# Graph network: gated, mean, relational and weighted neighbour sums with layer normalisation

A Trainium2 kernel in raw Bass, and a series of changes to it. Each change is traced through the code, then its result is given.

The kernel runs one program per engine under `nc.Block()`, and explicit semaphores order the engines. Edges are handled in 816 tiles of 128. The GPSIMD queue gathers table rows, the vector engine builds one-hot matrices, and the tensor engine multiplies the two into the PSUM tensor `acc`, while the scalar engine evaluates sigmoids and evacuates `work`. A flag `spread`, loaded as `far`, selects between two paths: `everywhere`, which spreads each tile over all node blocks, and a path that builds count and weight matrices stripe by stripe, stores them to DRAM and streams them back through five-slot rings. Counters such as `source_sum` and `dense_sum` start ahead by the number of buffers, so that one semaphore serves both data-ready and buffer-free waits.

## The inputs

The reference program's inputs, by name, type and shape:

~~~text
x: float32 [3125, 64]
src: int32 [103125]
dst: int32 [103125]
edge_type_16: int32 [103125]
edge_weight: float32 [103125]
L0_gnn_W_key: float32 [64, 64]
L0_gnn_b_key: float32 [64]
L0_gnn_W_query: float32 [64, 64]
L0_gnn_b_query: float32 [64]
L0_gnn_W_value: float32 [64, 64]
L0_gnn_b_value: float32 [64]
L0_gnn_W_skip: float32 [64, 64]
L0_gnn_b_skip: float32 [64]
L1_gnn_W1_l: float32 [64, 128]
L1_gnn_b1: float32 [128]
L1_gnn_W1_r: float32 [64, 128]
L1_gnn_W2_l: float32 [128, 64]
L1_gnn_b2: float32 [64]
L1_gnn_W2_r: float32 [128, 64]
L2_gnn_weight: float32 [16, 64, 64]
~~~

## The kernel

This version passes the check below. Parts that the changes do not touch are left out, as marked.

~~~python
from contextlib import ExitStack
import concourse.bass as bass
from concourse import mybir
N = 3125
D = 64
HID = 128
E = 103125
R = 16
P = 128
BLOCKS = -(-N // P)
FULL_BLOCKS = N // P
TAIL = N - FULL_BLOCKS * P
NPAD = BLOCKS * P
GROUP = 8
SLOTS = 3
TILES = -(-E // (P * GROUP * SLOTS)) * GROUP * SLOTS
ITERS = TILES // (GROUP * SLOTS)
CHUNKS = -(-TILES // P)
COLS = CHUNKS * P
WINDOW = 2 * P
WINDOWS = (BLOCKS + 1) // 2
BANK = 512
ACC_BANKS = 4
CNT0 = 2 * WINDOWS * D
PER_BANK = BANK // P
TCHUNKS = -(-BLOCKS // PER_BANK)
EPS = 1e-5
PASSES = 7
FAR = 4096.0
STRIPE = 16
STRIPES = P // STRIPE
ALL_STRIPES = BLOCKS * STRIPES
CAP = 6
PAIRS = STRIPE * BLOCKS
RING = 5
ROUNDS = BLOCKS // RING
def build(nc, x, src, dst, etype, weight, w_key, b_key, w_query, b_query, w_value, b_value,
# ... lines 38 to 42 left out
    ALU = mybir.AluOpType
    ACT = mybir.ActivationFunctionType
    AX = mybir.AxisListType
    ctx = ExitStack()
    with ctx:
        def sb(name, shape, dt=f32):
            return ctx.enter_context(nc.sbuf_tensor(name, shape, dt))
        def sem(name):
            return ctx.enter_context(nc.semaphore(name))
        def dram(name, shape, dt=f32):
            return nc.dram_tensor(name, shape, dt, kind="Internal").ap()
# ... lines 54 to 84 left out
        X = sb("X", [P, BLOCKS, D])
        H = sb("H", [P, BLOCKS, D])
# ... lines 87 to 100 left out
        ROWS = SLOTS * GROUP * D
        DESK = BLOCKS * 4 * D
# ... lines 103 to 113 left out
        A = 8 * COLS
        BELOW = ALL_STRIPES + 1
# ... lines 116 to 128 left out
        SPAN = WINDOWS * WINDOW
        A = 0
        BUILD = CAP * PAIRS + CAP * 4 * P + NPAD // 2 + 2 * NPAD
# ... lines 132 to 140 left out
        A = CAP * PAIRS
        low_hot = arena[:, A:A + CAP * 4 * P].bitcast(bf16).rearrange("p (s k m n) -> p s k m n", s=2, k=CAP, m=4)
        A += CAP * 4 * P
        count_strip = arena[:, A:A + NPAD // 2].bitcast(bf16).rearrange("p (b n) -> p b n", n=P)
        A += NPAD // 2
        source_strip = arena[:, A:A + NPAD].rearrange("p (b n) -> p b n", n=P)
        A += NPAD
        light_strip = arena[:, A:A + NPAD]
        count_ring = arena[:, 0:RING * NPAD // 2].bitcast(bf16).rearrange("p (s b n) -> p s b n", s=RING, n=P)
        light_ring = [arena[:, s * NPAD:(s + 1) * NPAD] for s in range(3)] + [desk[:, s * NPAD:(s + 1) * NPAD] for s in range(2)]
        rel_pair = sb("rel_pair", [P, 2, CAP])
        idx_slot = sb("idx_slot", [P, SLOTS, GROUP], i32)
        key_slot = sb("key_slot", [P, SLOTS, GROUP], i32)
        tile_min = sb("tile_min", [P, CHUNKS])
        tile_max = sb("tile_max", [P, CHUNKS])
        row_max = sb("row_max", [P, CHUNKS])
        found = sb("found", [1, 4])
        worst = sb("worst", [1, 1])
        row_i = agg[0:1, :, :].rearrange("a b d -> a (b d)")[:, 0:COLS].bitcast(i32)
        acc = ctx.enter_context(nc.psum_tensor("acc", [P, ACC_BANKS * BANK], f32))
        work = ctx.enter_context(nc.psum_tensor("work", [P, 4, BANK], f32))
        acc_blocks = acc[:, 0:BLOCKS * D].rearrange("p (b d) -> p b d", d=D)
        dense_bank = [work[:, k, :] for k in range(4)] + [acc[:, 0:BANK]]
        edges_in, weights_in, x_in = sem("edges_in"), sem("weights_in"), sem("x_in")
        pool_const, row_const = sem("pool_const"), sem("row_const")
        vec_step = sem("vec_step")
        fields_ready = sem("fields_ready")
        ends_ready = sem("ends_ready")
        edge_turned = sem("edge_turned")
        edge_copied = sem("edge_copied")
        below_ready, below_summed = sem("below_ready"), sem("below_summed")
        ends_stored, ends_loaded = sem("ends_stored"), sem("ends_loaded")
# ... lines 173 to 183 left out
        acc_free = sem("acc_free")
        acc_ready = sem("acc_ready")
        slot_open = [sem(f"slot_open{s}") for s in range(SLOTS)]
        idx_ready = [sem(f"idx_ready{s}") for s in range(SLOTS)]
        gathered = [sem(f"gathered{s}") for s in range(SLOTS)]
        hot_ready = [sem(f"hot_ready{s}") for s in range(SLOTS)]
        gate_in = [sem(f"gate_in{s}") for s in range(SLOTS)]
        gate_out = [sem(f"gate_out{s}") for s in range(SLOTS)]
        rel_ready = sem("rel_ready")
        build_hot = [sem(f"build_hot{s}") for s in range(2)]
        count_sum, count_taken = sem("count_sum"), sem("count_taken")
        source_sum, source_taken = sem("source_sum"), sem("source_taken")
        count_full, count_stored = sem("count_full"), sem("count_stored")
        source_full = sem("source_full")
        light_turned, light_taken = sem("light_turned"), sem("light_taken")
        light_full, light_stored = sem("light_full"), sem("light_stored")
        planes_ready = sem("planes_ready")
        count_in = [sem(f"count_in{s}") for s in range(RING)]
        dense_sum, dense_taken = sem("dense_sum"), sem("dense_taken")
        light_in = [sem(f"light_in{s}") for s in range(RING)]
        light_used = [sem(f"light_used{s}") for s in range(RING)]
        all_idx, all_hot, all_open = sem("all_idx"), sem("all_hot"), sem("all_open")
        all_rows = [sem(f"all_rows{p}") for p in range(PASSES)]
        all_gate_in, all_gate_out = sem("all_gate_in"), sem("all_gate_out")
        slot_taken, store_turn = sem("slot_taken"), sem("store_turn")
        out_stored = sem("out_stored")
        TURNS = ITERS + 1
        EDGE_FIELDS = 4
        FIELD_BANKS = -(-CHUNKS // PER_BANK)
        EDGE_BANKS = EDGE_FIELDS * FIELD_BANKS
        FULL_CHUNKS = E // (P * P)
        MORE = (E - FULL_CHUNKS * P * P) // P
        REST = E - FULL_CHUNKS * P * P - MORE * P
        GATE_BANKS = -(-BLOCKS // 2)
        SAGE1_BANKS = TCHUNKS
        SAGE2_BANKS = -(-BLOCKS // 4)
        REL_BANKS = 2 * BLOCKS
        SHARE = [(0, 1, 2), (3, 4, 5), (6, 7)]
        NEAR = {0: 0, 3: 1}
        block = ctx.enter_context(nc.Block())
        @block.sync
        def _(sp):
# ... lines 226 to 238 left out
            def by_block(tab):
                return tab.rearrange("(b p) d -> p b d", p=P)
            sp.wait_ge(table_ready, 1)
            sp.dma_start(by_block(key_tab), proj[:, :, 0:D]).then_inc(table_stored, 16)
            sp.dma_start(by_block(qv_tab), proj[:, :, D:3 * D]).then_inc(table_stored, 16)
            sp.wait_ge(setup_done, 1)
            far = sp.value_load(spread[0:1, 0:1], min_val=0, max_val=1)
            with sp.If(far == 0):
                sp.sem_inc(count_stored, 16)
                sp.sem_inc(light_stored, 16)
                with sp.Fori(0, BLOCKS) as b:
# ... lines 250 to 252 left out
                                 count_strip.rearrange("p b n -> p (b n)")).then_inc(count_stored, 16)
                    sp.wait_ge(light_full, b + 1)
                    sp.sem_inc(store_turn, 1)
                    sp.dma_start(light_d[bass.ds(b, 1), :, :].rearrange("a p n -> (a p) n"), light_strip).then_inc(light_stored, 16)
                sp.wait_ge(count_stored, 16 * BLOCKS + 16)
                sp.wait_ge(light_stored, 16 * BLOCKS + 16)
                for d in range(2):
                    with sp.Fori(0, ROUNDS) as r:
                        for s in range(RING):
                            sp.wait_ge(dense_sum, r * RING + (d * BLOCKS + s + 1))
                            sp.sem_inc(store_turn, 1)
                            sp.dma_start(count_ring[:, s, :, :].rearrange("p b n -> p (b n)"),
                                         count_d[bass.ds(r * RING + s, 1), :, :].rearrange("a p n -> (a p) n")).then_inc(count_in[s], 16)
            with sp.Else():
                sp.wait_ge(node_tab_ready, 1)
                sp.dma_start(by_block(node_tab[1]), H[:, :, :]).then_inc(node_tab_stored, 16)
                sp.wait_ge(node_tab_ready, 2)
                sp.dma_start(by_block(node_tab[2]), own[:, :, 0:D]).then_inc(node_tab_stored, 16)
            before = GATE_BANKS + SAGE1_BANKS + SAGE2_BANKS
            for b in range(BLOCKS):
                sp.wait_ge(product_copied, before + 2 * b + 2)
                sp.dma_start(rel_tab[b * P * R:(b + 1) * P * R, :].rearrange("(p r) d -> p (r d)", r=R),
                             rel_out[:, b % 4, :]).then_inc(rel_stored[b % 4], 16)
            with sp.If(far == 0):
                sp.wait_ge(acc_ready, 4)
                for d in range(3):
                    with sp.Fori(0, ROUNDS) as r:
                        for s in range(RING):
                            sp.wait_ge(light_used[s], r + (d * ROUNDS + 1))
                            sp.sem_inc(store_turn, 1)
                            sp.dma_start(light_ring[s], light_d[bass.ds(r * RING + s, 1), :, :].rearrange("a p n -> (a p) n")).then_inc(light_in[s], 16)
            with sp.Else():
                for k, (p, ready) in enumerate(((4, H), (5, agg), (6, agg))):
                    sp.wait_ge(node_tab_ready, 3 + k)
                    sp.dma_start(by_block(node_tab[p]), ready[:, :, :]).then_inc(node_tab_stored, 16)
            sp.wait_ge(table_ready, 2)
            sp.dma_start(out[0:FULL_BLOCKS * P, :].rearrange("(b p) d -> p b d", p=P),
                         X[:, 0:FULL_BLOCKS, :]).then_inc(out_stored, 16)
# ... lines 291 to 293 left out
        def _(pool):
# ... lines 295 to 305 left out
            for to, step in ((stripe0[:, :], STRIPE), (pair0[:, :], PAIRS), (iota_w[:, :], 1), (iota_h[:, :], 1), (iota_f, 1)):
                pool.iota(to, pattern=[[step, to.shape[1]]], base=0, channel_multiplier=0,
                          allow_small_or_imprecise_dtypes=True).then_inc(pool_const, 1)
            pool.wait_ge(setup_done, 1)
            far = pool.value_load(spread[0:1, 0:1], min_val=0, max_val=1)
            def gather(to, tab, idx, done):
                pool.indirect_dma_start(to, None, tab, bass.IndirectOffsetOnAxis(ap=idx, axis=0)).then_inc(done, 16)
            def near(p):
                q = NEAR[p]
                with pool.Fori(0, ITERS) as i:
                    for s in range(SLOTS):
                        pool.wait_ge(idx_ready[s], i + (q * TURNS + 1))
                        pool.wait_ge(slot_open[s], i + (q * TURNS + 1))
                        pool.sem_inc(slot_taken, 1)
                        for j in range(GROUP):
                            if p == 0:
                                gather(qv_rows[:, s, j, :], qv_tab, idx_slot[:, s, j:j + 1], gathered[s])
                                gather(key_rows[:, s, j, :], key_tab, key_slot[:, s, j:j + 1], gathered[s])
                            else:
                                gather(rows[:, s, j, :], rel_tab, idx_slot[:, s, j:j + 1], gathered[s])
            def everywhere(p):
                tab = (qv_tab, node_tab[1], node_tab[2], rel_tab, node_tab[4], node_tab[5], node_tab[6])[p]
                if p not in (0, 3):
                    pool.wait_ge(node_tab_stored, 16 * (1, 2, 3, 4, 5)[p - 1 if p < 3 else p - 2])
                with pool.Fori(0, TILES) as t:
                    pool.wait_ge(all_idx, t + (p * TILES + 1))
                    pool.sem_inc(slot_taken, 1)
                    gather((qv_rows if p == 0 else rows)[:, 0, 0, :], tab, idx_slot[:, 0, 0:1], all_rows[p])
                    if p == 0:
                        gather(key_rows[:, 0, 0, :], key_tab, key_slot[:, 0, 0:1], all_rows[p])
# ... lines 336 to 349 left out
        def _(vec):
            n = 0
            def done(last):
                nonlocal n
                last.then_inc(vec_step, 1)
                n += 1
                vec.wait_ge(vec_step, n)
# ... lines 357 to 377 left out
            for field in (dst_col, to_col, rel_col[:, :], w_col):
                for c in range(FIELD_BANKS):
                    vec.wait_ge(edge_turned, m + 1)
                    size = min(PER_BANK, CHUNKS - PER_BANK * c) * P
                    vec.tensor_copy(field[:, c * BANK:c * BANK + size], work[:, m % 3, 0:size]).then_inc(edge_copied, 1)
                    m += 1
            vec.wait_ge(edge_turned, m + 1)
            vec.tensor_copy(ends_t, work[0:CHUNKS, m % 3, 0:2 * P].rearrange("p (k q) -> p k q", k=2)).then_inc(edge_copied, 1)
            m += 1
            vec.wait_ge(edge_copied, m)
# ... lines 388 to 401 left out
            for c in range(2):
                vec.wait_ge(edge_turned, m + 1)
                vec.tensor_scalar(first_i[:, c * COLS // 2:(c + 1) * COLS // 2], work[:, m % 3, 0:COLS // 2],
                                  float(N - 1), None, ALU.min).then_inc(edge_copied, 1)
                m += 1
            vec.wait_ge(edge_copied, m)
# ... lines 408 to 421 left out
            done(vec.tensor_reduce(found[:, 2:3], check_row, AX.X, ALU.max))
            vec.wait_ge(below_summed, 1)
            sums = work[0:1, 3, 0:2 * BELOW].rearrange("a (k g) -> a k g", k=2)
            done(vec.tensor_copy(n_below[0:1, :, :], sums))
            vec.tensor_copy(first_tile[:, :], n_below[0:1, 0, 0:ALL_STRIPES])
            done(vec.tensor_tensor(check_row[:, 0:ALL_STRIPES], n_below[0:1, 1, 1:BELOW], n_below[0:1, 0, 0:ALL_STRIPES], ALU.subtract))
            done(vec.tensor_scalar(check_row[:, 0:ALL_STRIPES], check_row[:, 0:ALL_STRIPES], -float(CAP), None, ALU.add))
            done(vec.tensor_reduce(found[:, 3:4], check_row[:, 0:ALL_STRIPES], AX.X, ALU.max))
            done(vec.tensor_reduce(worst[:, :], found[:, :], AX.X, ALU.max))
            vec.tensor_scalar(spread[:, :], worst[:, :], -1e9, None, ALU.is_gt).then_inc(setup_done, 1)
            vec.wait_ge(setup_done, 1)
            far = vec.value_load(spread[0:1, 0:1], min_val=0, max_val=1)
            wide = [P, BLOCKS, D]
            def layernorm(nth):
                done(vec.tensor_reduce(row_sum[:, :], X[:, :, :], AX.X, ALU.add))
                done(vec.tensor_scalar(mean[:, :], row_sum[:, :], 1.0 / D, None, ALU.mult))
                done(vec.tensor_tensor(dev[:, :, :], X[:, :, :], mean[:, :].unsqueeze(2).to_broadcast(wide), ALU.subtract))
                done(vec.tensor_tensor(sq[:, :, :], dev[:, :, :], dev[:, :, :], ALU.mult))
                done(vec.tensor_reduce(sq_sum[:, :], sq[:, :, :], AX.X, ALU.add))
                vec.tensor_scalar(var[:, :], sq_sum[:, :], 1.0 / D, EPS, ALU.mult, ALU.add).then_inc(var_ready, 1)
                vec.wait_ge(std_ready, nth)
                done(vec.reciprocal(rstd[:, :], std[:, :]))
                done(vec.tensor_tensor(dev[:, :, :], dev[:, :, :], rstd[:, :].unsqueeze(2).to_broadcast(wide), ALU.mult))
            def split(of):
                done(vec.tensor_copy(planes[:, :, 0, :], of))
                done(vec.tensor_tensor(dev[:, :, :], of, planes[:, :, 0, :], ALU.subtract))
                done(vec.tensor_copy(planes[:, :, 1, :], dev[:, :, :]))
                done(vec.tensor_tensor(sq[:, :, :], dev[:, :, :], planes[:, :, 1, :], ALU.subtract))
                vec.tensor_copy(planes[:, :, 2, :], sq[:, :, :]).then_inc(planes_ready, 1)
            def build_stripe(b, k):
                g = b * STRIPES + k
                t = vec.value_load(first_tile[0:1, bass.ds(g, 1)], min_val=0, max_val=COLS - CAP)
                vec.wait_ge(source_sum, b * STRIPES + (k + 1))
                vec.tensor_scalar(rel_pair[:, k % 2, :], pair_col[:, bass.ds(t, CAP)], pair0[:, bass.ds(g, 1)], None,
                                  ALU.subtract).then_inc(rel_ready, 1)
                for c in range(CAP):
                    low = low_col[:, bass.ds(t + c, 1)]
                    vec.tensor_scalar(low_hot[:, k % 2, c, 0, :], iota_h[:, 0:P], low, None, ALU.is_equal)
                    for m in range(3):
                        vec.tensor_scalar(low_hot[:, k % 2, c, 1 + m, :], iota_h[:, 0:P], low, w_plane[m][:, bass.ds(t + c, 1)],
                                          ALU.is_equal, ALU.mult)
                vec.wait_ge(rel_ready, b * STRIPES + (k + 1))
                for c in range(CAP):
                    last = vec.tensor_scalar(pair_hot[:, k % 2, c, :], iota_h[:, :], rel_pair[:, k % 2, c:c + 1], None, ALU.is_equal)
                last.then_inc(build_hot[k % 2], 1)
            def near(p):
                q = NEAR[p]
                idx = rel_col if p == 3 else src_col
                ROWS16 = 16 * GROUP * (2 if p == 0 else 1)
                before = q * 2 * ITERS * 16 * GROUP
                def indices(s, t):
                    if p == 0:
                        vec.tensor_copy(key_slot[:, s, :], key_col[:, bass.ds(t, GROUP)])
                    vec.tensor_copy(idx_slot[:, s, :], idx[:, bass.ds(t, GROUP)]).then_inc(idx_ready[s], 1)
                def iteration(i, build):
                    for s in range(SLOTS):
                        vec.wait_ge(slot_open[s], i + (q * TURNS + 1))
                        for j in range(GROUP):
                            t = i * (SLOTS * GROUP) + (s * GROUP + j)
                            last = vec.tensor_scalar(hot[:, s, j, :], iota_w[:, :], dst_loc[:, bass.ds(t, 1)], None, ALU.is_equal)
                        if p:
                            last.then_inc(hot_ready[s], 1)
                        vec.wait_ge(gathered[s], i * ROWS16 + (before + ROWS16))
                        indices(s, i * (SLOTS * GROUP) + (SLOTS * GROUP + s * GROUP))
                        if p == 0:
                            vec.tensor_tensor(key_rows[:, s, :, :], key_rows[:, s, :, :],
                                              qv_rows[:, s, :, 0:D], ALU.add).then_inc(gate_in[s], 1)
                        if build:
                            for k in SHARE[s]:
                                build_stripe(i, k)
                        if p == 0:
                            vec.wait_ge(gate_out[s], i + 1)
                            vec.tensor_tensor(rows[:, s, :, :], key_rows[:, s, :, :],
                                              qv_rows[:, s, :, D:2 * D], ALU.mult).then_inc(hot_ready[s], 1)
                for s in range(SLOTS):
                    indices(s, s * GROUP)
                if p == 0:
                    with vec.Fori(0, BLOCKS) as i:
                        iteration(i, True)
                    with vec.Fori(BLOCKS, ITERS) as i:
                        iteration(i, False)
                else:
                    with vec.Fori(0, ITERS) as i:
                        iteration(i, False)
            def everywhere(p):
                idx = rel_col if p == 3 else key_col if p >= 4 else src_col
                to = to_col if p >= 4 else dst_col
                with vec.Fori(0, TILES) as t:
                    vec.wait_ge(all_open, t + (p * (TILES + 1) + 1))
                    if p == 0:
                        vec.tensor_copy(key_slot[:, 0, 0:1], key_col[:, bass.ds(t, 1)])
                    vec.tensor_copy(idx_slot[:, 0, 0:1], idx[:, bass.ds(t, 1)]).then_inc(all_idx, 1)
                    last = vec.tensor_scalar(wide_hot, iota_f, to[:, bass.ds(t, 1)],
                                             w_col[:, bass.ds(t, 1)] if p >= 4 else 1.0, ALU.is_equal, ALU.mult)
# ... lines 516 to 519 left out
                        vec.tensor_tensor(key_rows[:, 0, 0, :], key_rows[:, 0, 0, :],
                                          qv_rows[:, 0, 0, 0:D], ALU.add).then_inc(all_gate_in, 1)
                        vec.wait_ge(all_gate_out, t + 1)
                        vec.tensor_tensor(rows[:, 0, 0, :], key_rows[:, 0, 0, :],
                                          qv_rows[:, 0, 0, D:2 * D], ALU.mult).then_inc(all_hot, 1)
            def means(d):
                with vec.If(far == 0):
                    with vec.Fori(0, ROUNDS) as r:
                        for s in range(RING):
                            vec.wait_ge(dense_sum, r * RING + (d * BLOCKS + s + 1 + RING))
                            vec.tensor_reduce(agg[:, bass.ds(r * RING + s, 1), :].rearrange("p a f -> p (a f)"),
                                              dense_bank[s][:, 0:3 * D].rearrange("p (k f) -> p f k", k=3),
                                              AX.X, ALU.add).then_inc(dense_taken, 1)
                    vec.wait_ge(dense_taken, (d + 1) * BLOCKS + RING)
                    vec.tensor_tensor(agg[:, :, :], agg[:, :, :], rdeg[:, :].unsqueeze(2).to_broadcast(wide), ALU.mult).then_inc(acc_free, 1)
                with vec.Else():
                    everywhere(1 + d)
                    vec.wait_ge(acc_ready, 2 + d)
                    vec.tensor_tensor(agg[:, :, :], acc_blocks, rdeg[:, :].unsqueeze(2).to_broadcast(wide), ALU.mult).then_inc(acc_free, 1)
            vec.wait_ge(x_in, 32)
            layernorm(1)
            vec.tensor_scalar(H[:, :, :], dev[:, :, :], 0.0, None, ALU.max).then_inc(node_ready, 1)
            vec.wait_ge(product_copied, GATE_BANKS)
            done(vec.tensor_tensor(X[:, :, :], X[:, :, :], proj[:, :, 3 * D:4 * D], ALU.add))
# ... lines 544 to 548 left out
            vec.sem_inc(dense_taken, RING)
            vec.wait_ge(acc_ready, 1)
            vec.tensor_scalar(degree[:, :], acc[:, CNT0:CNT0 + BLOCKS], 1.0, None, ALU.max)
            done(vec.tensor_tensor(X[:, :, :], X[:, :, :], acc_blocks, ALU.add))
            vec.reciprocal(rdeg[:, :], degree[:, :]).then_inc(acc_free, 1)
            vec.wait_ge(acc_free, 1)
            layernorm(2)
            vec.wait_ge(turned, TCHUNKS)
            vec.tensor_scalar(H[:, :, :], dev[:, :, :], 0.0, None, ALU.max).then_inc(node_ready, 1)
            vec.wait_ge(node_ready, 2)
            vec.sem_inc(node_tab_ready, 1)
# ... lines 560 to 563 left out
            split(own[:, :, 0:D])
            vec.wait_ge(turned, 3 * TCHUNKS)
            means(1)
            vec.wait_ge(acc_free, 3)
# ... lines 568 to 570 left out
            layernorm(3)
            vec.tensor_scalar(H[:, :, :], dev[:, :, :], 0.0, None, ALU.max).then_inc(node_ready, 1)
            for k in range(4):
                vec.wait_ge(rel_stored[k], 16 * len(range(k, BLOCKS, 4)))
            with vec.If(far == 0):
                near(3)
            with vec.Else():
                everywhere(3)
            vec.wait_ge(acc_ready, 4)
            done(vec.tensor_tensor(X[:, :, :], X[:, :, :], acc_blocks, ALU.add))
            layernorm(4)
# ... lines 582 to 586 left out
            for d in range(3):
                with vec.If(far == 0):
                    vec.wait_ge(acc_ready, 5 + d)
                with vec.Else():
                    everywhere(4 + d)
                    vec.wait_ge(acc_ready, 5 + d)
                if d < 2:
                    done(vec.tensor_copy(agg[:, :, :], acc_blocks))
# ... lines 595 to 601 left out
        def _(act):
# ... lines 603 to 616 left out
            act.dma_start(rel_sb[:, :, :], w_rel.rearrange("r i o -> i r o")).then_inc(weights_in, 16)
            act.wait_ge(setup_done, 1)
            far = act.value_load(spread[0:1, 0:1], min_val=0, max_val=1)
            def root(nth):
                act.wait_ge(var_ready, nth)
                act.activation(std[:, :], var[:, :], ACT.Sqrt).then_inc(std_ready, 1)
            def take_turned(nth, to):
                for c in range(TCHUNKS):
                    size = min(PER_BANK, BLOCKS - PER_BANK * c) * P
                    act.wait_ge(turned, nth * TCHUNKS + c + 1)
                    act.activation(to[0:D, c * BANK:c * BANK + size], work[0:D, c % 4, 0:size], ACT.Copy).then_inc(turned_copied, 1)
            def take_stripe(b, k):
                at = slice(k * STRIPE, (k + 1) * STRIPE)
                if k == 0:
                    act.wait_ge(count_stored, b * 16 + 16)
                act.wait_ge(count_sum, b * STRIPES + (k + 1))
                last = act.activation(count_strip[:, :, at], work[:, 0, 0:PAIRS].rearrange("p (n b) -> p b n", n=STRIPE), ACT.Copy)
                last.then_inc(count_taken, 1)
                act.wait_ge(source_sum, b * STRIPES + (k + 3))
                act.activation(source_strip[:, :, at], work[:, 1, 0:PAIRS].rearrange("p (n b) -> p b n", n=STRIPE),
                               ACT.Copy).then_inc(source_taken, 1)
            root(1)
            take_turned(0, hT)
            for c in range(GATE_BANKS):
                k = min(2, BLOCKS - 2 * c)
                act.wait_ge(product, c + 1)
                act.activation(proj[:, 2 * c:2 * c + k, :], work[:, c % 4, 0:k * 4 * D].rearrange("p (b n) -> p b n", b=k),
                               ACT.Copy).then_inc(product_copied, 1)
            act.wait_ge(product_copied, GATE_BANKS)
            act.sem_inc(table_ready, 1)
            with act.If(far == 0):
# ... lines 648 to 650 left out
                def iteration(i, build):
                    for s in range(SLOTS):
                        act.wait_ge(gate_in[s], i + 1)
                        act.activation(key_rows[:, s, :, :], key_rows[:, s, :, :], ACT.Sigmoid).then_inc(gate_out[s], 1)
                        if build:
                            for k in SHARE[s]:
                                take_stripe(i, k)
                    if build:
                        act.wait_ge(count_taken, i * STRIPES + (STRIPES + 1))
                        act.sem_inc(count_full, 1)
                        act.wait_ge(source_taken, i * STRIPES + (STRIPES + 1))
                        act.sem_inc(source_full, 1)
                        act.wait_ge(light_stored, i * 16 + 16)
                        for c in range(TCHUNKS):
                            size = min(PER_BANK, BLOCKS - PER_BANK * c) * P
                            act.wait_ge(light_turned, i * TCHUNKS + (c + 1))
                            act.activation(light_strip[:, c * BANK:c * BANK + size], work[:, 2 + c % 2, 0:size], ACT.Copy).then_inc(light_taken, 1)
                        act.wait_ge(light_taken, i * TCHUNKS + (TCHUNKS + 1))
                        act.sem_inc(light_full, 1)
                with act.Fori(0, BLOCKS) as i:
# ... lines 671 to 704 left out
        def _(pe):
# ... lines 706 to 709 left out
            for field in (dst_f, src_f, rel_f, w_raw):
# ... lines 711 to 717 left out
                if m == 2 * FIELD_BANKS:
                    pe.wait_ge(below_ready, 2)
                    pe.matmul(work[0:1, 3, 0:2 * BELOW], ones[:, 0:1], n_below.rearrange("p k g -> p (k g)"), start=True, stop=True).then_inc(below_summed, 1)
            pe.wait_ge(edge_copied, m - 2)
            pe.wait_ge(ends_ready, 1)
            pe.transpose(work[0:CHUNKS, m % 3, 0:P], tile_min[:, :], ident[:, :])
            pe.transpose(work[0:CHUNKS, m % 3, P:2 * P], tile_max[:, :], ident[:, :]).then_inc(edge_turned, 1)
            m += 1
            pe.wait_ge(ends_loaded, 16)
            for c in range(2):
                pe.wait_ge(edge_copied, m - 2)
                pe.matmul(work[:, m % 3, 0:COLS // 2], ones[0:1, :], ends_row[:, 0, c * COLS // 2:(c + 1) * COLS // 2], start=True, stop=True).then_inc(edge_turned, 1)
                m += 1
            pe.wait_ge(edge_copied, m)
            pe.wait_ge(setup_done, 1)
            far = pe.value_load(spread[0:1, 0:1], min_val=0, max_val=1)
            def turn(nth, of):
                for c in range(TCHUNKS):
                    if c >= 4:
                        pe.wait_ge(turned_copied, nth * TCHUNKS + c - 3)
                    for j in range(min(PER_BANK, BLOCKS - PER_BANK * c)):
                        last = pe.transpose(work[0:D, c % 4, j * P:(j + 1) * P], of[:, PER_BANK * c + j, :], ident[:, :])
                    last.then_inc(turned, 1)
            def add(lhs, rhs, at):
                return pe.matmul(acc[:, at], lhs, rhs, start=False, stop=True, skip_group_check=True)
            def zero():
                for k in range(ACC_BANKS):
                    last = pe.matmul(acc[:, k * BANK:(k + 1) * BANK], zeros[:, 0:P], zeros[:, :], start=True, stop=True, skip_group_check=True)
                return last
            def finish():
                add(zeros[:, 0:P], zeros[:, 0:1], slice(ACC_BANKS * BANK - 1, ACC_BANKS * BANK)).then_inc(acc_ready, 1)
            def build_stripe(b, k):
                pe.wait_ge(build_hot[k % 2], b * (STRIPES // 2) + (k // 2 + 1))
                pe.wait_ge(count_taken, b * STRIPES + (k + 1))
                for c in range(CAP):
                    last = pe.matmul(work[:, 0, 0:PAIRS], low_hot[:, k % 2, c, 0, :], pair_hot[:, k % 2, c, :],
                                     start=c == 0, stop=c == CAP - 1)
                last.then_inc(count_sum, 1)
                pe.wait_ge(source_taken, b * STRIPES + (k + 1))
                for c in range(CAP):
                    for m in range(3):
                        last = pe.matmul(work[:, 1, 0:PAIRS], low_hot[:, k % 2, c, 1 + m, :], pair_hot[:, k % 2, c, :],
                                         start=c + m == 0, stop=c == CAP - 1 and m == 2)
                last.then_inc(source_sum, 1)
            def near(p):
                q = NEAR[p]
                zero().then_inc(slot_open[0], 1)
                for s in range(1, SLOTS):
                    pe.sem_inc(slot_open[s], 1)
                def iteration(i, build):
                    for s in range(SLOTS):
                        if build:
                            for k in SHARE[s]:
                                build_stripe(i, k)
                        pe.wait_ge(hot_ready[s], i + (q * ITERS + 1))
                        if p:
                            pe.wait_ge(gathered[s], i * (16 * GROUP) + (2 * ITERS + 1) * 16 * GROUP)
                        for j in range(GROUP):
                            t = i * (SLOTS * GROUP) + (s * GROUP + j)
                            b = pe.value_load(block_row[0:1, bass.ds(t, 1)], min_val=0, max_val=BLOCKS - 1)
                            for h in range(2):
                                lhs = hot[:, s, j, h * P:(h + 1) * P]
                                last = add(lhs, rows[:, s, j, :], bass.ds(b * D + h * D, D))
                                if p == 0:
                                    last = add(lhs, ones[:, 0:1], bass.ds(b + (CNT0 + h), 1))
                        last.then_inc(slot_open[s], 1)
                    if build:
                        pe.wait_ge(source_full, i + 1)
                        for c in range(TCHUNKS):
                            if c != 1:
                                pe.wait_ge(light_taken, i * TCHUNKS + max(c, 1))
                            for j in range(min(PER_BANK, BLOCKS - PER_BANK * c)):
                                last = pe.transpose(work[:, 2 + c % 2, j * P:(j + 1) * P], source_strip[:, PER_BANK * c + j, :], ident[:, :])
                            last.then_inc(light_turned, 1)
                if p == 0:
                    pe.sem_inc(source_sum, 2)
                    pe.sem_inc(dense_sum, RING)
                    with pe.Fori(0, BLOCKS) as i:
                        iteration(i, True)
                    with pe.Fori(BLOCKS, ITERS) as i:
                        iteration(i, False)
                else:
                    with pe.Fori(0, ITERS) as i:
                        iteration(i, False)
                finish()
            def everywhere(p):
# ... lines 804 to 807 left out
                        pe.wait_ge(all_rows[p], t * 16 + 16)
                    for b in range(2 * WINDOWS):
                        lhs = wide_hot[:, b * P:(b + 1) * P]
                        last = add(lhs, rows[:, 0, 0, :], slice(b * D, (b + 1) * D))
                        if p == 0:
                            last = add(lhs, ones[:, 0:1], slice(CNT0 + b, CNT0 + b + 1))
                    last.then_inc(all_open, 1)
                finish()
            def counts(d):
                pe.wait_ge(planes_ready, d + 1)
                with pe.Fori(0, ROUNDS) as r:
                    for s in range(RING):
                        pe.wait_ge(count_in[s], r * 16 + (d * ROUNDS * 16 + 16))
                        pe.wait_ge(dense_taken, r * RING + (d * BLOCKS + s + 1))
                        for h in range(BLOCKS):
                            last = pe.matmul(dense_bank[s][:, 0:3 * D], count_ring[:, s, h, :],
                                             planes[:, h, :, :].rearrange("p k f -> p (k f)"), start=h == 0, stop=h == BLOCKS - 1)
                        last.then_inc(dense_sum, 1)
                finish()
            def lights(d):
                cur = H if d == 0 else agg
                zero()
                if d == 0:
                    for s in range(RING):
                        pe.sem_inc(light_used[s], 1)
                with pe.Fori(0, ROUNDS) as r:
                    for s in range(RING):
                        pe.wait_ge(light_in[s], r * 16 + (d * ROUNDS * 16 + 16))
                        for b in range(BLOCKS):
                            last = add(light_ring[s][:, b * P:(b + 1) * P],
                                       cur[:, bass.ds(r * RING + s, 1), :].rearrange("p a f -> p (a f)"), slice(b * D, (b + 1) * D))
                        last.then_inc(light_used[s], 1)
                finish()
            pe.wait_ge(weights_in, 15 * 16)
            pe.wait_ge(node_ready, 1)
            turn(0, H)
            pe.wait_ge(turned_copied, TCHUNKS)
            for c in range(GATE_BANKS):
                if c >= 4:
# ... lines 847 to 857 left out
            turn(1, H)
            pe.wait_ge(turned_copied, 2 * TCHUNKS)
            pe.wait_ge(acc_free, 1)
            with pe.If(far == 0):
# ... lines 862 to 865 left out
            turn(2, agg)
            pe.wait_ge(turned_copied, 3 * TCHUNKS)
            before = GATE_BANKS
            for c in range(SAGE1_BANKS):
# ... lines 870 to 872 left out
                pe.matmul(work[:, c % 4, 0:size], w1l_sb[:, :], mT[:, c * BANK:c * BANK + size], start=True, stop=False)
                pe.matmul(work[:, c % 4, 0:size], w1r_sb[:, :], hT[0:D, c * BANK:c * BANK + size], start=False, stop=True).then_inc(product, 1)
            before += SAGE1_BANKS
            pe.wait_ge(product_copied, before)
# ... lines 877 to 913 left out
_INS = ['x', 'src', 'dst', 'edge_type_16', 'edge_weight', 'L0_gnn_W_key', 'L0_gnn_b_key', 'L0_gnn_W_query', 'L0_gnn_b_query',
        'L0_gnn_W_value', 'L0_gnn_b_value', 'L0_gnn_W_skip', 'L0_gnn_b_skip', 'L1_gnn_W1_l', 'L1_gnn_b1', 'L1_gnn_W1_r',
        'L1_gnn_W2_l', 'L1_gnn_b2', 'L1_gnn_W2_r', 'L2_gnn_weight']
def kernel(**inputs):
# ... lines 918 to 923 left out
    for name in _INS:
        a = _np.ascontiguousarray(inputs[name])
        arrays[f"in_{name}_dram"] = a
        args.append(nc.dram_tensor(f"in_{name}_dram", a.shape, _mybir.dt.from_np(a.dtype), kind="ExternalInput").ap())
    args.append(nc.dram_tensor("out_0_dram", (N, D), _mybir.dt.float32, kind="ExternalOutput").ap())
# ... lines 929 to 932 left out
~~~

## The check

Each version is built for the chip and then run in the instruction-level simulator with its race detector on. The run must end, and the outputs must be finite and agree with the reference within bounds. A version can fail by a data race (a PSUM bank conflict among them), a semaphore race, a deadlock, NaN or inf, wrong values, a read of memory that it has not written, or a refusal by the build. The simulator fills memory that was never written with NaN and refuses most reads of bytes that still belong to an earlier tile.

## Change 1, to the kernel above

~~~diff
--- before.py
+++ after.py
@@ -191,6 +191,7 @@
         gate_out = [sem(f"gate_out{s}") for s in range(SLOTS)]
         rel_ready = sem("rel_ready")
         build_hot = [sem(f"build_hot{s}") for s in range(2)]
+        build_used = [sem(f"build_used{s}") for s in range(2)]
         count_sum, count_taken = sem("count_sum"), sem("count_taken")
         source_sum, source_taken = sem("source_sum"), sem("source_taken")
         count_full, count_stored = sem("count_full"), sem("count_stored")
@@ -199,6 +200,7 @@
         light_full, light_stored = sem("light_full"), sem("light_stored")
         planes_ready = sem("planes_ready")
         count_in = [sem(f"count_in{s}") for s in range(RING)]
+        count_used = [sem(f"count_used{s}") for s in range(RING)]
         dense_sum, dense_taken = sem("dense_sum"), sem("dense_taken")
         light_in = [sem(f"light_in{s}") for s in range(RING)]
         light_used = [sem(f"light_used{s}") for s in range(RING)]
@@ -259,7 +261,7 @@
                 for d in range(2):
                     with sp.Fori(0, ROUNDS) as r:
                         for s in range(RING):
-                            sp.wait_ge(dense_sum, r * RING + (d * BLOCKS + s + 1))
+                            sp.wait_ge(count_used[s], r + (d * ROUNDS + 1))
                             sp.sem_inc(store_turn, 1)
                             sp.dma_start(count_ring[:, s, :, :].rearrange("p b n -> p (b n)"),
                                          count_d[bass.ds(r * RING + s, 1), :, :].rearrange("a p n -> (a p) n")).then_inc(count_in[s], 16)
@@ -428,7 +430,7 @@
             done(vec.tensor_scalar(check_row[:, 0:ALL_STRIPES], check_row[:, 0:ALL_STRIPES], -float(CAP), None, ALU.add))
             done(vec.tensor_reduce(found[:, 3:4], check_row[:, 0:ALL_STRIPES], AX.X, ALU.max))
             done(vec.tensor_reduce(worst[:, :], found[:, :], AX.X, ALU.max))
-            vec.tensor_scalar(spread[:, :], worst[:, :], -1e9, None, ALU.is_gt).then_inc(setup_done, 1)
+            vec.tensor_scalar(spread[:, :], worst[:, :], 0.0, None, ALU.is_gt).then_inc(setup_done, 1)
             vec.wait_ge(setup_done, 1)
             far = vec.value_load(spread[0:1, 0:1], min_val=0, max_val=1)
             wide = [P, BLOCKS, D]
@@ -450,8 +452,8 @@
                 vec.tensor_copy(planes[:, :, 2, :], sq[:, :, :]).then_inc(planes_ready, 1)
             def build_stripe(b, k):
                 g = b * STRIPES + k
-                t = vec.value_load(first_tile[0:1, bass.ds(g, 1)], min_val=0, max_val=COLS - CAP)
-                vec.wait_ge(source_sum, b * STRIPES + (k + 1))
+                t = vec.value_load(first_tile[0:1, bass.ds(g, 1)], min_val=0, max_val=COLS - P)
+                vec.wait_ge(build_used[k % 2], b * (STRIPES // 2) + (k // 2 + 1))
                 vec.tensor_scalar(rel_pair[:, k % 2, :], pair_col[:, bass.ds(t, CAP)], pair0[:, bass.ds(g, 1)], None,
                                   ALU.subtract).then_inc(rel_ready, 1)
                 for c in range(CAP):
@@ -526,7 +528,7 @@
                 with vec.If(far == 0):
                     with vec.Fori(0, ROUNDS) as r:
                         for s in range(RING):
-                            vec.wait_ge(dense_sum, r * RING + (d * BLOCKS + s + 1 + RING))
+                            vec.wait_ge(dense_sum, r * RING + (d * BLOCKS + s + 1))
                             vec.tensor_reduce(agg[:, bass.ds(r * RING + s, 1), :].rearrange("p a f -> p (a f)"),
                                               dense_bank[s][:, 0:3 * D].rearrange("p (k f) -> p f k", k=3),
                                               AX.X, ALU.add).then_inc(dense_taken, 1)
@@ -632,7 +634,7 @@
                 act.wait_ge(count_sum, b * STRIPES + (k + 1))
                 last = act.activation(count_strip[:, :, at], work[:, 0, 0:PAIRS].rearrange("p (n b) -> p b n", n=STRIPE), ACT.Copy)
                 last.then_inc(count_taken, 1)
-                act.wait_ge(source_sum, b * STRIPES + (k + 3))
+                act.wait_ge(source_sum, b * STRIPES + (k + 1))
                 act.activation(source_strip[:, :, at], work[:, 1, 0:PAIRS].rearrange("p (n b) -> p b n", n=STRIPE),
                                ACT.Copy).then_inc(source_taken, 1)
             root(1)
@@ -759,6 +761,7 @@
                         last = pe.matmul(work[:, 1, 0:PAIRS], low_hot[:, k % 2, c, 1 + m, :], pair_hot[:, k % 2, c, :],
                                          start=c + m == 0, stop=c == CAP - 1 and m == 2)
                 last.then_inc(source_sum, 1)
+                pe.sem_inc(build_used[k % 2], 1)
             def near(p):
                 q = NEAR[p]
                 zero().then_inc(slot_open[0], 1)
@@ -790,8 +793,8 @@
                                 last = pe.transpose(work[:, 2 + c % 2, j * P:(j + 1) * P], source_strip[:, PER_BANK * c + j, :], ident[:, :])
                             last.then_inc(light_turned, 1)
                 if p == 0:
-                    pe.sem_inc(source_sum, 2)
-                    pe.sem_inc(dense_sum, RING)
+                    for k in range(2):
+                        pe.sem_inc(build_used[k], 1)
                     with pe.Fori(0, BLOCKS) as i:
                         iteration(i, True)
                     with pe.Fori(BLOCKS, ITERS) as i:
@@ -814,6 +817,9 @@
                     last.then_inc(all_open, 1)
                 finish()
             def counts(d):
+                if d == 0:
+                    for s in range(RING):
+                        pe.sem_inc(count_used[s], 1)
                 pe.wait_ge(planes_ready, d + 1)
                 with pe.Fori(0, ROUNDS) as r:
                     for s in range(RING):
@@ -823,6 +829,7 @@
                             last = pe.matmul(dense_bank[s][:, 0:3 * D], count_ring[:, s, h, :],
                                              planes[:, h, :, :].rearrange("p k f -> p (k f)"), start=h == 0, stop=h == BLOCKS - 1)
                         last.then_inc(dense_sum, 1)
+                        pe.sem_inc(count_used[s], 1)
                 finish()
             def lights(d):
                 cur = H if d == 0 else agg
~~~

The change replaces early increments of `source_sum` and `dense_sum` with new semaphores `build_used` and `count_used`, sets the `spread` threshold to 0.0, and bounds `first_tile` loads by `COLS - P`. Two things are to be checked: whether `build_used` and `count_used` rise only after the matmuls have finished reading `low_hot`, `pair_hot` and `count_ring`, and whether every loaded `first_tile` value lies within `COLS - P`.

`low_hot` and `pair_hot` have two slots, chosen by `k % 2`. For stripe 0 the tensor engine reads slot 0 in 6 count and 18 source matmuls; the last carries `last.then_inc(source_sum, 1)`, and `pe.sem_inc(build_used[k % 2], 1)` follows as an instruction of its own. When `worst` is at most 0.0 this path runs, and the vector engine rewrites slot 0 for stripe 2 once `build_used[0]` reads 2, the starting 1 plus that increment.

The Trainium skill ("PSUM — Partial Sum Buffer") says that a sequencer instruction waits for earlier ones to be dispatched, not completed. Stripes 0, 1 and 2 are built back to back under `SHARE[0]`, with no wait on a matmul of stripe 0. The rewrite of `low_hot` is therefore unordered against the count matmuls' reads.

`count_used` has the same fault, but `counts` runs after this pass. The bound `COLS - P` is 768; with `CAP` of 6, tiles from 774 on would belong to no stripe, yet the edges fill 806. That concerns the last tiles, whereas the race comes at stripe 2.

Verdict: it fails with a data race.

Result: the version failed with a data race.

~~~text
RaceCondition: Single-core race (core 0)
WRITE(arena) without proper synchronization with prior op READ(arena) which is PE instruction #88, but this WRITE is only synchronized with PE instructions through #87.
Prior Instruction I-3687 :  PE Matmult wait:S[count_taken]>=R[PE_tmp_3684] out=[dt.float32@work_set:[[2048, 128], [1, 400]]] in=[dt.bfloat16@arena_set:[[26944, 128], [1, 400]], dt.bfloat16@arena_set+4800:[[26944, 128], [1, 128]]] start_tensor_calc=True stop_tensor_calc=False tile_size=(128, 128) tile_position=(0, 0) 
[cut]
~~~

## Change 2, to the kernel above

~~~diff
--- before.py
+++ after.py
@@ -191,6 +191,7 @@
         gate_out = [sem(f"gate_out{s}") for s in range(SLOTS)]
         rel_ready = sem("rel_ready")
         build_hot = [sem(f"build_hot{s}") for s in range(2)]
+        build_used = [sem(f"build_used{s}") for s in range(2)]
         count_sum, count_taken = sem("count_sum"), sem("count_taken")
         source_sum, source_taken = sem("source_sum"), sem("source_taken")
         count_full, count_stored = sem("count_full"), sem("count_stored")
@@ -199,6 +200,7 @@
         light_full, light_stored = sem("light_full"), sem("light_stored")
         planes_ready = sem("planes_ready")
         count_in = [sem(f"count_in{s}") for s in range(RING)]
+        count_used = [sem(f"count_used{s}") for s in range(RING)]
         dense_sum, dense_taken = sem("dense_sum"), sem("dense_taken")
         light_in = [sem(f"light_in{s}") for s in range(RING)]
         light_used = [sem(f"light_used{s}") for s in range(RING)]
@@ -259,7 +261,7 @@
                 for d in range(2):
                     with sp.Fori(0, ROUNDS) as r:
                         for s in range(RING):
-                            sp.wait_ge(dense_sum, r * RING + (d * BLOCKS + s + 1))
+                            sp.wait_ge(count_used[s], r + (d * ROUNDS + 1))
                             sp.sem_inc(store_turn, 1)
                             sp.dma_start(count_ring[:, s, :, :].rearrange("p b n -> p (b n)"),
                                          count_d[bass.ds(r * RING + s, 1), :, :].rearrange("a p n -> (a p) n")).then_inc(count_in[s], 16)
@@ -428,7 +430,7 @@
             done(vec.tensor_scalar(check_row[:, 0:ALL_STRIPES], check_row[:, 0:ALL_STRIPES], -float(CAP), None, ALU.add))
             done(vec.tensor_reduce(found[:, 3:4], check_row[:, 0:ALL_STRIPES], AX.X, ALU.max))
             done(vec.tensor_reduce(worst[:, :], found[:, :], AX.X, ALU.max))
-            vec.tensor_scalar(spread[:, :], worst[:, :], -1e9, None, ALU.is_gt).then_inc(setup_done, 1)
+            vec.tensor_scalar(spread[:, :], worst[:, :], 0.0, None, ALU.is_gt).then_inc(setup_done, 1)
             vec.wait_ge(setup_done, 1)
             far = vec.value_load(spread[0:1, 0:1], min_val=0, max_val=1)
             wide = [P, BLOCKS, D]
@@ -450,8 +452,8 @@
                 vec.tensor_copy(planes[:, :, 2, :], sq[:, :, :]).then_inc(planes_ready, 1)
             def build_stripe(b, k):
                 g = b * STRIPES + k
-                t = vec.value_load(first_tile[0:1, bass.ds(g, 1)], min_val=0, max_val=COLS - CAP)
-                vec.wait_ge(source_sum, b * STRIPES + (k + 1))
+                t = vec.value_load(first_tile[0:1, bass.ds(g, 1)], min_val=0, max_val=COLS - P)
+                vec.wait_ge(build_used[k % 2], b * (STRIPES // 2) + (k // 2 + 1))
                 vec.tensor_scalar(rel_pair[:, k % 2, :], pair_col[:, bass.ds(t, CAP)], pair0[:, bass.ds(g, 1)], None,
                                   ALU.subtract).then_inc(rel_ready, 1)
                 for c in range(CAP):
@@ -526,7 +528,7 @@
                 with vec.If(far == 0):
                     with vec.Fori(0, ROUNDS) as r:
                         for s in range(RING):
-                            vec.wait_ge(dense_sum, r * RING + (d * BLOCKS + s + 1 + RING))
+                            vec.wait_ge(dense_sum, r * RING + (d * BLOCKS + s + 1))
                             vec.tensor_reduce(agg[:, bass.ds(r * RING + s, 1), :].rearrange("p a f -> p (a f)"),
                                               dense_bank[s][:, 0:3 * D].rearrange("p (k f) -> p f k", k=3),
                                               AX.X, ALU.add).then_inc(dense_taken, 1)
@@ -759,6 +761,7 @@
                         last = pe.matmul(work[:, 1, 0:PAIRS], low_hot[:, k % 2, c, 1 + m, :], pair_hot[:, k % 2, c, :],
                                          start=c + m == 0, stop=c == CAP - 1 and m == 2)
                 last.then_inc(source_sum, 1)
+                pe.sem_inc(build_used[k % 2], 1)
             def near(p):
                 q = NEAR[p]
                 zero().then_inc(slot_open[0], 1)
@@ -790,8 +793,8 @@
                                 last = pe.transpose(work[:, 2 + c % 2, j * P:(j + 1) * P], source_strip[:, PER_BANK * c + j, :], ident[:, :])
                             last.then_inc(light_turned, 1)
                 if p == 0:
-                    pe.sem_inc(source_sum, 2)
-                    pe.sem_inc(dense_sum, RING)
+                    for k in range(2):
+                        pe.sem_inc(build_used[k], 1)
                     with pe.Fori(0, BLOCKS) as i:
                         iteration(i, True)
                     with pe.Fori(BLOCKS, ITERS) as i:
@@ -814,6 +817,9 @@
                     last.then_inc(all_open, 1)
                 finish()
             def counts(d):
+                if d == 0:
+                    for s in range(RING):
+                        pe.sem_inc(count_used[s], 1)
                 pe.wait_ge(planes_ready, d + 1)
                 with pe.Fori(0, ROUNDS) as r:
                     for s in range(RING):
@@ -823,6 +829,7 @@
                             last = pe.matmul(dense_bank[s][:, 0:3 * D], count_ring[:, s, h, :],
                                              planes[:, h, :, :].rearrange("p k f -> p (k f)"), start=h == 0, stop=h == BLOCKS - 1)
                         last.then_inc(dense_sum, 1)
+                        pe.sem_inc(count_used[s], 1)
                 finish()
             def lights(d):
                 cur = H if d == 0 else agg
~~~

The change moves buffer release to new semaphores `build_used` and `count_used`, drops the early increments of `source_sum` and `dense_sum`, and sets the `spread` threshold to 0.0. Two things are to be checked: whether `build_used` and `count_used` rise only after the matmuls have read their buffers, and whether the `source_sum` count awaited in `take_stripe` is reached by the increments that remain.

Slot 0 of `low_hot` is read by stripe 0's 24 matmuls and rewritten by the vector engine for stripe 2. The rewrite waits for `build_used[0]` at 2: one from the start, one from `pe.sem_inc(build_used[k % 2], 1)`. A `sem_inc` runs on the sequencer, which waits only until earlier matmuls are dispatched; completion is signalled by `last.then_inc(source_sum, 1)`, which the vector engine no longer awaits. The value 2 can stand while stripe 0's matmuls are still reading, so the write to `low_hot` races with them. `count_used` is raised the same way, in a later phase.

`take_stripe` still has `act.wait_ge(source_sum, b * STRIPES + (k + 3))`, which is 3 for stripe 0. The starting two are gone, so stripe 0 brings 1. The source matmuls of stripe 1 wait for `source_taken` at 2, which comes only from the activation behind that wait: scalar waits for tensor, tensor for scalar. This is a deadlock too, but the vector engine's stripe 2 needs only `build_used[0]`, so the race is met before everything stalls.

Verdict: it fails with a data race.

Result: the version failed with a data race.

~~~text
RaceCondition: Single-core race (core 0)
WRITE(arena) without proper synchronization with prior op READ(arena) which is PE instruction #88, but this WRITE is only synchronized with PE instructions through #87.
Prior Instruction I-3689 :  PE Matmult wait:S[count_taken]>=R[PE_tmp_3686] out=[dt.float32@work_set:[[2048, 128], [1, 400]]] in=[dt.bfloat16@arena_set:[[26944, 128], [1, 400]], dt.bfloat16@arena_set+4800:[[26944, 128], [1, 128]]] start_tensor_calc=True stop_tensor_calc=False tile_size=(128, 128) tile_position=(0, 0) 
[cut]
~~~

## Change 3, to the kernel above

This one passes the check and is taken as given; later changes start from it.

~~~diff
--- before.py
+++ after.py
@@ -278,6 +278,8 @@
                 for d in range(3):
                     with sp.Fori(0, ROUNDS) as r:
                         for s in range(RING):
+                            if d == 0 and s == 3:
+                                sp.wait_ge(acc_ready, 4)
                             sp.wait_ge(light_used[s], r + (d * ROUNDS + 1))
                             sp.sem_inc(store_turn, 1)
                             sp.dma_start(light_ring[s], light_d[bass.ds(r * RING + s, 1), :, :].rearrange("a p n -> (a p) n")).then_inc(light_in[s], 16)
@@ -428,7 +430,7 @@
             done(vec.tensor_scalar(check_row[:, 0:ALL_STRIPES], check_row[:, 0:ALL_STRIPES], -float(CAP), None, ALU.add))
             done(vec.tensor_reduce(found[:, 3:4], check_row[:, 0:ALL_STRIPES], AX.X, ALU.max))
             done(vec.tensor_reduce(worst[:, :], found[:, :], AX.X, ALU.max))
-            vec.tensor_scalar(spread[:, :], worst[:, :], -1e9, None, ALU.is_gt).then_inc(setup_done, 1)
+            vec.tensor_scalar(spread[:, :], worst[:, :], 0.0, None, ALU.is_gt).then_inc(setup_done, 1)
             vec.wait_ge(setup_done, 1)
             far = vec.value_load(spread[0:1, 0:1], min_val=0, max_val=1)
             wide = [P, BLOCKS, D]
~~~

## Change 4, on top of change 3

~~~diff
--- before.py
+++ after.py
@@ -148,7 +148,7 @@
         light_strip = arena[:, A:A + NPAD]
         count_ring = arena[:, 0:RING * NPAD // 2].bitcast(bf16).rearrange("p (s b n) -> p s b n", s=RING, n=P)
         light_ring = [arena[:, s * NPAD:(s + 1) * NPAD] for s in range(3)] + [desk[:, s * NPAD:(s + 1) * NPAD] for s in range(2)]
-        rel_pair = sb("rel_pair", [P, 2, CAP])
+        rel_pair = sb("rel_pair", [P, CAP])
         idx_slot = sb("idx_slot", [P, SLOTS, GROUP], i32)
         key_slot = sb("key_slot", [P, SLOTS, GROUP], i32)
         tile_min = sb("tile_min", [P, CHUNKS])
@@ -156,7 +156,7 @@
         row_max = sb("row_max", [P, CHUNKS])
         found = sb("found", [1, 4])
         worst = sb("worst", [1, 1])
-        row_i = agg[0:1, :, :].rearrange("a b d -> a (b d)")[:, 0:COLS].bitcast(i32)
+        row_i = sb("row_i", [1, COLS], i32)
         acc = ctx.enter_context(nc.psum_tensor("acc", [P, ACC_BANKS * BANK], f32))
         work = ctx.enter_context(nc.psum_tensor("work", [P, 4, BANK], f32))
         acc_blocks = acc[:, 0:BLOCKS * D].rearrange("p (b d) -> p b d", d=D)
@@ -191,6 +191,7 @@
         gate_out = [sem(f"gate_out{s}") for s in range(SLOTS)]
         rel_ready = sem("rel_ready")
         build_hot = [sem(f"build_hot{s}") for s in range(2)]
+        build_used = [sem(f"build_used{s}") for s in range(2)]
         count_sum, count_taken = sem("count_sum"), sem("count_taken")
         source_sum, source_taken = sem("source_sum"), sem("source_taken")
         count_full, count_stored = sem("count_full"), sem("count_stored")
@@ -199,6 +200,7 @@
         light_full, light_stored = sem("light_full"), sem("light_stored")
         planes_ready = sem("planes_ready")
         count_in = [sem(f"count_in{s}") for s in range(RING)]
+        count_used = [sem(f"count_used{s}") for s in range(RING)]
         dense_sum, dense_taken = sem("dense_sum"), sem("dense_taken")
         light_in = [sem(f"light_in{s}") for s in range(RING)]
         light_used = [sem(f"light_used{s}") for s in range(RING)]
@@ -259,7 +261,7 @@
                 for d in range(2):
                     with sp.Fori(0, ROUNDS) as r:
                         for s in range(RING):
-                            sp.wait_ge(dense_sum, r * RING + (d * BLOCKS + s + 1))
+                            sp.wait_ge(count_used[s], r + (d * ROUNDS + 1))
                             sp.sem_inc(store_turn, 1)
                             sp.dma_start(count_ring[:, s, :, :].rearrange("p b n -> p (b n)"),
                                          count_d[bass.ds(r * RING + s, 1), :, :].rearrange("a p n -> (a p) n")).then_inc(count_in[s], 16)
@@ -278,8 +280,6 @@
                 for d in range(3):
                     with sp.Fori(0, ROUNDS) as r:
                         for s in range(RING):
-                            if d == 0 and s == 3:
-                                sp.wait_ge(acc_ready, 4)
                             sp.wait_ge(light_used[s], r + (d * ROUNDS + 1))
                             sp.sem_inc(store_turn, 1)
                             sp.dma_start(light_ring[s], light_d[bass.ds(r * RING + s, 1), :, :].rearrange("a p n -> (a p) n")).then_inc(light_in[s], 16)
@@ -452,10 +452,10 @@
                 vec.tensor_copy(planes[:, :, 2, :], sq[:, :, :]).then_inc(planes_ready, 1)
             def build_stripe(b, k):
                 g = b * STRIPES + k
-                t = vec.value_load(first_tile[0:1, bass.ds(g, 1)], min_val=0, max_val=COLS - CAP)
-                vec.wait_ge(source_sum, b * STRIPES + (k + 1))
-                vec.tensor_scalar(rel_pair[:, k % 2, :], pair_col[:, bass.ds(t, CAP)], pair0[:, bass.ds(g, 1)], None,
+                t = vec.value_load(first_tile[0:1, bass.ds(g, 1)], min_val=0, max_val=COLS - P)
+                vec.tensor_scalar(rel_pair[:, :], pair_col[:, bass.ds(t, CAP)], pair0[:, bass.ds(g, 1)], None,
                                   ALU.subtract).then_inc(rel_ready, 1)
+                vec.wait_ge(build_used[k % 2], b * (STRIPES // 2) + (k // 2 + 1))
                 for c in range(CAP):
                     low = low_col[:, bass.ds(t + c, 1)]
                     vec.tensor_scalar(low_hot[:, k % 2, c, 0, :], iota_h[:, 0:P], low, None, ALU.is_equal)
@@ -464,7 +464,7 @@
                                           ALU.is_equal, ALU.mult)
                 vec.wait_ge(rel_ready, b * STRIPES + (k + 1))
                 for c in range(CAP):
-                    last = vec.tensor_scalar(pair_hot[:, k % 2, c, :], iota_h[:, :], rel_pair[:, k % 2, c:c + 1], None, ALU.is_equal)
+                    last = vec.tensor_scalar(pair_hot[:, k % 2, c, :], iota_h[:, :], rel_pair[:, c:c + 1], None, ALU.is_equal)
                 last.then_inc(build_hot[k % 2], 1)
             def near(p):
                 q = NEAR[p]
@@ -528,7 +528,7 @@
                 with vec.If(far == 0):
                     with vec.Fori(0, ROUNDS) as r:
                         for s in range(RING):
-                            vec.wait_ge(dense_sum, r * RING + (d * BLOCKS + s + 1 + RING))
+                            vec.wait_ge(dense_sum, r * RING + (d * BLOCKS + s + 1))
                             vec.tensor_reduce(agg[:, bass.ds(r * RING + s, 1), :].rearrange("p a f -> p (a f)"),
                                               dense_bank[s][:, 0:3 * D].rearrange("p (k f) -> p f k", k=3),
                                               AX.X, ALU.add).then_inc(dense_taken, 1)
@@ -792,8 +792,8 @@
                                 last = pe.transpose(work[:, 2 + c % 2, j * P:(j + 1) * P], source_strip[:, PER_BANK * c + j, :], ident[:, :])
                             last.then_inc(light_turned, 1)
                 if p == 0:
-                    pe.sem_inc(source_sum, 2)
-                    pe.sem_inc(dense_sum, RING)
+                    for k in range(2):
+                        pe.sem_inc(build_used[k], 1)
                     with pe.Fori(0, BLOCKS) as i:
                         iteration(i, True)
                     with pe.Fori(BLOCKS, ITERS) as i:
@@ -816,6 +816,9 @@
                     last.then_inc(all_open, 1)
                 finish()
             def counts(d):
+                if d == 0:
+                    for s in range(RING):
+                        pe.sem_inc(count_used[s], 1)
                 pe.wait_ge(planes_ready, d + 1)
                 with pe.Fori(0, ROUNDS) as r:
                     for s in range(RING):
@@ -825,6 +828,7 @@
                             last = pe.matmul(dense_bank[s][:, 0:3 * D], count_ring[:, s, h, :],
                                              planes[:, h, :, :].rearrange("p k f -> p (k f)"), start=h == 0, stop=h == BLOCKS - 1)
                         last.then_inc(dense_sum, 1)
+                        pe.sem_inc(count_used[s], 1)
                 finish()
             def lights(d):
                 cur = H if d == 0 else agg
~~~

The change gives `row_i` its own tensor, makes `rel_pair` single-buffered, removes the added `acc_ready` wait, and replaces early increments of `source_sum` and `dense_sum` with semaphores `build_used` and `count_used`. Two things are to be checked: whether `build_used` is raised often enough for every wait in the vector engine's `build_stripe`, and whether the `source_sum` count awaited in `take_stripe` can be reached.

The tensor engine raises `build_used[0]` and `build_used[1]` once each before the loop, and its `build_stripe` raises neither. The vector engine's stripe 2 waits for 2, which never comes. `take_stripe` waits for `source_sum` at 3 on stripe 0, but the starting two are gone, and stripe 1's source matmuls need `source_taken` at 2, which follows that very wait. Both places stall.

An earlier line is met first. `rel_pair` is now one buffer, `[P, CAP]`. Stripe 0's six `pair_hot` instructions each read a column of it, and stripe 1 then overwrites all six with `vec.tensor_scalar(rel_pair[:, :],`. Between them stand `last.then_inc(build_hot[k % 2], 1)`, which the vector engine does not await, and a `value_load`. The `rel_ready` wait covers stripe 0's write, not these reads, and the `build_used` wait comes after the overwrite.

The Trainium skill ("VectorE: DVE Perf Modes") says the drain between vector instructions is no data-visibility fence. With no semaphore between reads and write, this is a data race. Stripe 1's write needs nothing from the stalled waits, so it precedes the deadlock.

Verdict: it fails with a data race.

Result: the version failed with a data race.

~~~text
RaceCondition: Single-core race (core 0)
WRITE(rel_pair) without proper synchronization with prior op READ(rel_pair) which is DVE instruction #113, but this WRITE is only synchronized with DVE instructions through #88.
Prior Instruction I-1203 : DVE TensorScalarPtr wait:S[rel_ready]>=R[DVE_tmp_1200] out=[dt.bfloat16@arena_set:[[26944, 128], [1, 400]]] in=[dt.float16@iota_h_set:[[400, 128], [1, 400]], dt.float32@rel_pair_set:[[6, 128], [1, 1]]] op0=AluOpType.is_equal reverse0=False op1=AluOpType.bypass reverse1=False apply_transpose=False is_tensor_scalar_addr=False is_scalar_tensor_tensor=False is_tensor_tensor_scan=False negate_second_output=False 
[cut]
~~~
